# Reordering the FFN tail, the down-weight preparation and the first input load across the engine queues of a hand-synchronised decoder layer

A Trainium2 kernel in raw Bass, reviewed for correctness before it was run.

## The reference

~~~python
import numpy as np
import jax
import jax.numpy as jnp
def _softmax(x, axis=-1):
    return jax.nn.softmax(x, axis=axis)
def _gelu(x):
    return jax.nn.gelu(x, approximate=True)
def _silu(x):
    return jax.nn.silu(x)
def _sigmoid(x):
    return jax.nn.sigmoid(x)
def _layernorm(x, axis=-1, eps=1e-05):
    m = jnp.mean(x, axis=axis, keepdims=True)
    v = jnp.var(x, axis=axis, keepdims=True)
    return (x - m) / jnp.sqrt(v + eps)
def _scatter_add(tgt, idx, src, axis=0):
    return tgt.at[idx].add(src)
def _segment_sum(src, seg, n):
    return jax.ops.segment_sum(src, seg, n)
kernel_name = 'mk_decoder_preln_d1_seqx_r8_3325a3'
def setup_inputs(seed: int=0):
    np.random.seed(seed)
    _w = jnp.asarray
    def _rec_inputs():
        import jax
        import jax.numpy as jnp
        _rk = jax.random.key(seed)
        x = 0.5 + 0.2887 * jax.random.normal(jax.random.fold_in(_rk, 1), (4, 256, 256), jnp.float32)
        _lenS = 256 - jax.random.randint(jax.random.fold_in(_rk, 7), (4,), 0, max(1, 256 // 4) + 1, jnp.int32)
        _lenS2 = 256 - jax.random.randint(jax.random.fold_in(_rk, 8), (4,), 0, max(1, 256 // 4) + 1, jnp.int32)
        _ctx_512P = jax.random.normal(jax.random.fold_in(_rk, 11), (4, 16, 64), jnp.float32)
        _ctx_512c = jax.random.dirichlet(jax.random.fold_in(_rk, 511), 0.3 * jnp.ones((16,), jnp.float32), (4, 256))
        _ctx_512t = jnp.einsum('bsk,bkd->bsd', _ctx_512c, _ctx_512P)
        _ctx_512t = _ctx_512t * jax.lax.rsqrt(jnp.mean(jnp.square(_ctx_512t)) + 1e-12) * 0.953939
        ctx_512 = 7.22013e-05 + 1.00017 * (_ctx_512t + 0.3 * jax.random.normal(jax.random.fold_in(_rk, 611), (4, 256, 64), jnp.float32))
        _validS = jnp.arange(256)[None, :] < _lenS[:, None]
        _validS2 = jnp.arange(256)[None, :] < _lenS2[:, None]
        _causal = jnp.tril(jnp.ones((256, 256), dtype=bool))
        mask_SxS2_bk1 = jnp.broadcast_to(_validS2[0:1, :], (256, 256))
        mask_BxS2_bf0 = jnp.logical_not(jnp.ones((4, 256), dtype=bool))
        return (x, ctx_512, mask_SxS2_bk1, mask_BxS2_bf0)
    x, ctx_512, mask_SxS2_bk1, mask_BxS2_bf0 = _rec_inputs()
    def _L0_attn_setup():
        import jax, jax.numpy as jnp
        import numpy as np
        HID = 256
        HEADS = 16
        HD = HID // HEADS
        EPS = 1e-06
        def _heads(x, b, s):
            return x.reshape(b, s, HEADS, HD).transpose(0, 2, 1, 3)
        key = jax.random.key(seed)
        ks = jax.random.split(key, 9)
        s = 1.0 / np.sqrt(HID)
        return {'hidden_states': jax.random.normal(ks[0], (4, 512, HID), jnp.float32), 'q_w': jax.random.normal(ks[1], (HID, HID), jnp.float32) * s, 'q_b': jnp.zeros((HID,), jnp.float32), 'k_w': jax.random.normal(ks[2], (HID, HID), jnp.float32) * s, 'k_b': jnp.zeros((HID,), jnp.float32), 'v_w': jax.random.normal(ks[3], (HID, HID), jnp.float32) * s, 'v_b': jnp.zeros((HID,), jnp.float32), 'o_w': jax.random.normal(ks[4], (HID, HID), jnp.float32) * s, 'o_b': jnp.zeros((HID,), jnp.float32)}
    _L0_attn_all = _L0_attn_setup()
    _L0_attn_in = {k: v for k, v in _L0_attn_all.items() if k in ('q_w', 'q_b', 'k_w', 'k_b', 'v_w', 'v_b', 'o_w', 'o_b')}
    del _L0_attn_all
    def _L0_xattn_setup():
        import jax, jax.numpy as jnp
        import numpy as np
        B, S, H = (8, 256, 64)
        key = jax.random.key(seed)
        kq, kk, kqc, kwq, kwk = jax.random.split(key, 5)
        q = jax.random.normal(kq, (B, S, H), dtype=jnp.float32)
        k = jax.random.normal(kk, (B, S, H), dtype=jnp.float32)
        qc_score = jax.random.uniform(kqc, (B, S, S), dtype=jnp.float32)
        attn_mask = jnp.triu(jnp.ones((S, S), dtype=bool), k=1)
        key_padding_mask = jnp.zeros((B, S), dtype=bool)
        scale = 1.0 / np.sqrt(H)
        Wq = jax.random.normal(kwq, (H, H), dtype=jnp.float32) * scale
        Wk = jax.random.normal(kwk, (H, H), dtype=jnp.float32) * scale
        bq = jnp.zeros((H,), dtype=jnp.float32)
        bk = jnp.zeros((H,), dtype=jnp.float32)
        return {'q': q, 'k': k, 'attn_mask': attn_mask, 'key_padding_mask': key_padding_mask, 'qc_score': qc_score, 'Wq': Wq, 'bq': bq, 'Wk': Wk, 'bk': bk}
    _L0_xattn_all = _L0_xattn_setup()
    _L0_xattn_in = {k: v for k, v in _L0_xattn_all.items() if k in ('Wq', 'bq', 'Wk', 'bk')}
    del _L0_xattn_all
    def _L0_ffn_setup():
        import jax, jax.numpy as jnp
        import numpy as np
        HIDDEN = 256
        INTER = 1024
        SCALE = 64.0
        def fwht(x):
            orig_shape = x.shape
            n = orig_shape[-1]
            x = x.reshape(-1, n)
            h = 1
            while h < n:
                x = x.reshape(-1, n // (2 * h), 2, h)
                a, b = (x[:, :, 0, :], x[:, :, 1, :])
                x = jnp.stack([a + b, a - b], axis=2).reshape(-1, n)
                h *= 2
            return (x / jnp.sqrt(jnp.asarray(n, x.dtype))).reshape(orig_shape)
        key = jax.random.key(seed)
        ks = jax.random.split(key, 8)
        inp = jax.random.normal(ks[0], (4, 256, HIDDEN), dtype=jnp.float32)
        SU_ug = jnp.where(jax.random.bernoulli(ks[1], 0.5, (HIDDEN,)), 1.0, -1.0).astype(jnp.float32)
        SU_dp = jnp.where(jax.random.bernoulli(ks[2], 0.5, (INTER,)), 1.0, -1.0).astype(jnp.float32)
        Wscale_ug = jax.random.uniform(ks[3], (2 * INTER,), jnp.float32, 0.5, 1.5)
        Wscale_dp = jax.random.uniform(ks[4], (HIDDEN,), jnp.float32, 0.5, 1.5)
        W_up = jax.random.normal(ks[5], (INTER, HIDDEN), dtype=jnp.float32) * 0.02
        W_gate = jax.random.normal(ks[6], (INTER, HIDDEN), dtype=jnp.float32) * 0.02
        W_down = jax.random.normal(ks[7], (HIDDEN, INTER), dtype=jnp.float32) * 0.02
        return {'input': inp, 'SU_ug': SU_ug, 'SU_dp': SU_dp, 'Wscale_ug': Wscale_ug, 'Wscale_dp': Wscale_dp, 'W_up': W_up, 'W_gate': W_gate, 'W_down': W_down}
    _L0_ffn_all = _L0_ffn_setup()
    _L0_ffn_in = {k: v for k, v in _L0_ffn_all.items() if k in ('SU_ug', 'SU_dp', 'Wscale_ug', 'Wscale_dp', 'W_up', 'W_gate', 'W_down')}
    del _L0_ffn_all
    return {'x': x, 'ctx_512': ctx_512, 'mask_SxS2_bk1': mask_SxS2_bk1, 'mask_BxS2_bf0': mask_BxS2_bf0, 'L0_attn_q_w': _L0_attn_in['q_w'], 'L0_attn_q_b': _L0_attn_in['q_b'], 'L0_attn_k_w': _L0_attn_in['k_w'], 'L0_attn_k_b': _L0_attn_in['k_b'], 'L0_attn_v_w': _L0_attn_in['v_w'], 'L0_attn_v_b': _L0_attn_in['v_b'], 'L0_attn_o_w': _L0_attn_in['o_w'], 'L0_attn_o_b': _L0_attn_in['o_b'], 'L0_xattn_Wq': _L0_xattn_in['Wq'], 'L0_xattn_bq': _L0_xattn_in['bq'], 'L0_xattn_Wk': _L0_xattn_in['Wk'], 'L0_xattn_bk': _L0_xattn_in['bk'], 'L0_ffn_SU_ug': _L0_ffn_in['SU_ug'], 'L0_ffn_SU_dp': _L0_ffn_in['SU_dp'], 'L0_ffn_Wscale_ug': _L0_ffn_in['Wscale_ug'], 'L0_ffn_Wscale_dp': _L0_ffn_in['Wscale_dp'], 'L0_ffn_W_up': _L0_ffn_in['W_up'], 'L0_ffn_W_gate': _L0_ffn_in['W_gate'], 'L0_ffn_W_down': _L0_ffn_in['W_down']}
def reference(x, ctx_512, mask_SxS2_bk1, mask_BxS2_bf0, L0_attn_q_w, L0_attn_q_b, L0_attn_k_w, L0_attn_k_b, L0_attn_v_w, L0_attn_v_b, L0_attn_o_w, L0_attn_o_b, L0_xattn_Wq, L0_xattn_bq, L0_xattn_Wk, L0_xattn_bk, L0_ffn_SU_ug, L0_ffn_SU_dp, L0_ffn_Wscale_ug, L0_ffn_Wscale_dp, L0_ffn_W_up, L0_ffn_W_gate, L0_ffn_W_down):
    import jax
    import jax.numpy as jnp
    def _L0_attn_ref(hidden_states, q_w, q_b, k_w, k_b, v_w, v_b, o_w, o_b):
        import jax, jax.numpy as jnp
        import numpy as np
        HID = 256
        HEADS = 16
        HD = HID // HEADS
        EPS = 1e-06
        def _heads(x, b, s):
            return x.reshape(b, s, HEADS, HD).transpose(0, 2, 1, 3)
        b, s, _ = hidden_states.shape
        q = _heads(hidden_states @ q_w.T + q_b, b, s)
        k = _heads(hidden_states @ k_w.T + k_b, b, s)
        v = _heads(hidden_states @ v_w.T + v_b, b, s)
        qp = jax.nn.elu(q) + 1.0
        kp = jax.nn.elu(k) + 1.0
        kv = jnp.einsum('bhsd,bhse->bhde', kp, v)
        z = jnp.einsum('bhsd,bhd->bhs', qp, kp.sum(axis=2))[..., None]
        attn = jnp.einsum('bhsd,bhde->bhse', qp, kv) / (z + EPS)
        out = attn.transpose(0, 2, 1, 3).reshape(b, s, HID)
        return out @ o_w.T + o_b
    def _L0_xattn_ref(q, k, attn_mask, key_padding_mask, qc_score, Wq, bq, Wk, bk):
        import jax, jax.numpy as jnp
        import numpy as np
        B, S, H = (8, 256, 64)
        qp = jnp.einsum('bsh,oh->bso', q, Wq) + bq
        kp = jnp.einsum('bth,oh->bto', k, Wk) + bk
        scaling = jnp.asarray(float(H) ** (-0.5), dtype=qp.dtype)
        scores = jnp.einsum('bsh,bth->bst', qp, kp) * scaling
        scores = scores * qc_score
        mask = attn_mask[None, :, :] | key_padding_mask[:, None, :]
        scores = jnp.where(mask, -jnp.inf, scores)
        return jax.nn.softmax(scores, axis=-1)
    def _L0_ffn_ref(input, SU_ug, SU_dp, Wscale_ug, Wscale_dp, W_up, W_gate, W_down):
        import jax, jax.numpy as jnp
        import numpy as np
        HIDDEN = 256
        INTER = 1024
        SCALE = 64.0
        def fwht(x):
            orig_shape = x.shape
            n = orig_shape[-1]
            x = x.reshape(-1, n)
            h = 1
            while h < n:
                x = x.reshape(-1, n // (2 * h), 2, h)
                a, b = (x[:, :, 0, :], x[:, :, 1, :])
                x = jnp.stack([a + b, a - b], axis=2).reshape(-1, n)
                h *= 2
            return (x / jnp.sqrt(jnp.asarray(n, x.dtype))).reshape(orig_shape)
        n = SU_ug.shape[0]
        x = input.reshape(-1, n)
        x = fwht(x * SU_ug) / SCALE
        x_up = x @ W_up.T * (Wscale_ug[:INTER] * SCALE)
        x_gate = x @ W_gate.T * (Wscale_ug[INTER:] * SCALE)
        x = jax.nn.silu(x_gate) * x_up
        x = fwht(x * SU_dp) / SCALE
        x = x @ W_down.T * (Wscale_dp * SCALE)
        return x.reshape(input.shape)
    x = x + _L0_attn_ref(_layernorm(x, axis=-1), L0_attn_q_w, L0_attn_q_b, L0_attn_k_w, L0_attn_k_b, L0_attn_v_w, L0_attn_v_b, L0_attn_o_w, L0_attn_o_b)
    x = x + _L0_xattn_ref(ctx_512, ctx_512, mask_SxS2_bk1, mask_BxS2_bf0, _layernorm(x, axis=-1), L0_xattn_Wq, L0_xattn_bq, L0_xattn_Wk, L0_xattn_bk)
    x = x + _L0_ffn_ref(_layernorm(x, axis=-1), L0_ffn_SU_ug, L0_ffn_SU_dp, L0_ffn_Wscale_ug, L0_ffn_Wscale_dp, L0_ffn_W_up, L0_ffn_W_gate, L0_ffn_W_down)
    return x
_drawn_inputs = setup_inputs
def setup_inputs(seed=0):
    import zlib
    import numpy as np
    out = dict(_drawn_inputs(seed))
    spreads = {'L0_attn_q_b': (0.0, 0.8),
     'L0_attn_k_b': (0.0, 0.8),
     'L0_attn_v_b': (0.0, 0.1),
     'L0_attn_o_b': (0.0, 0.1),
     'L0_xattn_bq': (0.0, 0.8),
     'L0_xattn_bk': (0.0, 0.8)}
    factors = {'L0_attn_q_w': 3.333, 'L0_ffn_Wscale_dp': 3.316}
    for name, (base, spread) in spreads.items():
        noise = np.random.default_rng([zlib.crc32(name.encode()), seed]).standard_normal(out[name].shape)
        drawn = base * np.exp(spread * noise) if base else spread * noise
        out[name] = jnp.asarray(drawn.astype(out[name].dtype))
    for name, factor in factors.items():
        out[name] = (out[name] * factor).astype(out[name].dtype)
    return out
~~~

## The kernel before

This version passed the check below.

Parts that the change does not touch are left out, as marked.

~~~python
import concourse.bass as bass
import numpy as np
from concourse import mybir
from contextlib import ExitStack
F32 = mybir.dt.float32
F32R = mybir.dt.float32r
BF16 = mybir.dt.bfloat16
U8 = mybir.dt.uint8
ALU = mybir.AluOpType
ACT = mybir.ActivationFunctionType
AX = mybir.AxisListType
P = 128
BATCH, SEQ, HID = 4, 256, 256
CTX = 64
HD = 16
INTER = 1024
TOK = BATCH * SEQ
TILES = TOK // P
HALVES = 2
HT = TILES // HALVES
HTOK = TOK // HALVES
BPH = BATCH // HALVES
FB = HID // P
JB = INTER // P
CB = TOK // 512
LN_EPS = 1e-5
Z_EPS = 1e-6
BANKS = 8
WARM = 19
MASKED = 3.0e35
HIGHEST = 1.0e20
V_QB, V_SUG, V_SUD, V_WSUG, V_WSD, V_XB = 0, 2, 4, 12, 28, 30
V_COLS = 32
UG_ORDER = (0, 2, 1, 3)
TAIL_AT = {3: "x2T", 4: "x3T", 6: "xh"}
def hadamard(n):
    h = np.ones((1, 1), np.float32)
    while h.shape[0] < n:
        h = np.block([[h, h], [h, -h]])
    return h.astype(np.float32)
def schedule():
    order = [(("xnT", 0, 0), 0), (("xnT", 0, 1), 1), (("qp", 0), 2), (("kp", 0), 3), (("q", 0, 0), 4), (("q", 0, 1), 5),
             (("kv", 0), 6), (("kv", 1), 7), (("kv", 2), 0), (("kv", 3), 1), (("xnT", 1, 0), 4), (("xnT", 1, 1), 5),
             (("qp", 1), 2), (("kp", 1), 3), (("state", 0), 6), (("state", 1), 7), (("q", 1, 0), 0), (("q", 1, 1), 1),
             (("z", 0), 4), (("z", 1), 5), (("num", 0), 2), (("num", 1), 3), (("score", 0), 6), (("kv", 4), 7),
             (("kv", 5), 0), (("rz", 0), 1), (("rz", 1), 4), (("kv", 6), 5), (("kv", 7), 6), (("score", 1), 7),
             (("out", 0), 2), (("out", 1), 3), (("state", 2), 0), (("state", 3), 1), (("score", 2), 4),
             (("score", 3), 5), (("z", 2), 2), (("z", 3), 3), (("num", 2), 0), (("num", 3), 1),
             (("wd", 0), 6), (("wd", 1), 7), (("wd", 2), 4), (("wd", 3), 5), (("rz", 2), 2), (("rz", 3), 3),
             (("out", 2), 0), (("out", 3), 1),
             (("x3T", 0, 0), 2), (("x3T", 0, 1), 3), (("xh", 0, 0), 0), (("xh", 0, 1), 1)]
    for h in range(HALVES):
        for j in range(JB):
            order += [(("gate", h, j), 2 - 2 * (j % 2)), (("up", h, j), 3 - 2 * (j % 2))]
            if j == 2:
                order += [(("y", h, o), 4 + o) for o in range(FB)]
            if h == 0 and j == 2:
                order += [(("x2T", 0, f), 6 + f) for f in range(FB)]
            if h == 0 and j in TAIL_AT:
                order += [((TAIL_AT[j], 1, f), 6 + f) for f in range(FB)]
    return order
def decoder_kernel(nc, x, ctx_t, w_qkv, w_o, w_x, w_ug, w_d, vec, row, mask_ss, mask_key, const, out):
    order = schedule()
    bank_of, turn_of, uses = {}, {}, [0] * BANKS
    for group, bank in order:
        bank_of[group], turn_of[group] = bank, uses[bank]
        uses[bank] += 1
    stack = ExitStack()
    with stack:
        def sb(name, shape, dt=F32):
            return stack.enter_context(nc.sbuf_tensor(name, shape, dt))
        def sem(name):
            return stack.enter_context(nc.semaphore(name))
        xs = sb("x_res", [P, TILES, HID])
        wqkv = sb("wqkv", [P, 2, FB, 3 * HID], F32R)
        wo = sb("wo", [P, FB, HID])
        wx = sb("wx", [CTX, 2 * CTX])
        ctx_buf = sb("ctx_buf", [P, TOK])
        ctxT = ctx_buf[0:CTX, :]
        vecs = sb("vecs", [P, V_COLS])
        rows = sb("rows", [P, 3 * HID])
        HPB = P // HD
# ... lines 83 to 107 left out
        VW = P + 2
# ... lines 109 to 123 left out
        xs3 = sb("xs3", [P, 2, FB, HTOK], F32R)
        wd_raw = sb("wd_raw", [P, JB, HID])
        wd_alt = sb("wd_alt", [P, JB, HID])
        xh = sb("xh", [P, 2, HALVES, FB, HTOK], F32R)
        sg = eq
        wd_a, wd_b = wd_raw[:, :, :], wd_alt[:, :, :]
        qkv_raw = stage[:, :, :, :].rearrange("p a f n -> p (a f n)")[:, 0:FB * 3 * HID]\
            .rearrange("p (f n) -> p f n", f=FB)
        hsp = dpre[:, :, :, :].rearrange("p l (n r) o -> p l n (r o)", r=2)
        HR = 4
        x2T = score[:, :, :].rearrange("p (h f a) s -> p h f (a s)", h=HALVES, f=FB)
        bank = [stack.enter_context(nc.psum_tensor(f"bank{i}", [P, 512], F32)) for i in range(BANKS)]
        full = [sem(f"bank_full{i}") for i in range(BANKS)]
        read = [sem(f"bank_read{i}") for i in range(BANKS)]
        def B(*group):
            return bank[bank_of[group]]
        def wait_full(eng, *group):
            eng.wait_ge(full[bank_of[group]], turn_of[group] + 1)
        def read_of(*group):
            return read[bank_of[group]]
        def wait_read(eng, *group):
            eng.wait_ge(read[bank_of[group]], turn_of[group] + 1)
        ld = {n: sem("ld_" + n) for n in ("x0", "x1", "ctx", "wx", "qkv", "wo", "vec", "row", "cst", "mss", "mkey",
                                          "ug0", "ug1", "ug2", "ug3", "wd", "out0", "out1", "out2", "out3")}
        names = ("had_ready junk_ready w_hi w_lo mhalf_ready ones_ready mor mbias xb "
                 "stats1 aggr1 eps1 rstd1 xn1 stats2 aggr2 eps2 rstd2 stats3 aggr3 eps3 rstd3 xn3 "
                 "qkp_a qkp_d scores xnT_hi eq q kt ek rk kp z_spread z_inv "
                 "sx logit prob rsum x2 ug_hi ug_lo_v ug_lo_p fly fly_b fly_d pre_hi pre_lo wd_f wd_hi wd_lo wd_used "
                 "xs_hi xs_lo xh_hi xh_lo x2T silu h h_hi h_lo h_used y").split()
        s = {n: sem("s_" + n) for n in names}
        block = stack.enter_context(nc.Block())
        def h_slot_free(eng, n):
            m = n - HR
            if m >= 0 and m % JB == JB - 1:
                wait_full(eng, "y", m // JB, FB - 1)
            elif m >= 0:
                eng.wait_ge(s["h_used"], m + 1 - m // JB)
        @block.sync
        def _(sp):
            sp.dma_start(xs[:, 0:HT, :], x[:, 0:HT, :]).then_inc(ld["x0"], 16)
            sp.dma_start(qkv_raw, w_qkv).then_inc(ld["qkv"], 16)
            sp.dma_start(xs[:, HT:TILES, :], x[:, HT:TILES, :]).then_inc(ld["x1"], 16)
            sp.dma_start(wd_a, w_d).then_inc(ld["wd"], 16)
            sp.dma_start(rows[:, :], row.partition_broadcast(P)).then_inc(ld["row"], 16)
            sp.dma_start(mss[:, :, :], mask_ss).then_inc(ld["mss"], 16)
            sp.dma_start(mkey[:, :, :], mask_key.partition_broadcast(P)).then_inc(ld["mkey"], 16)
            sp.dma_start(wo[:, :, :], w_o).then_inc(ld["wo"], 16)
            for n, c in enumerate(UG_ORDER):
                if n < 2:
                    sp.wait_ge(s["w_hi"], 2)
                    sp.wait_ge(s["w_lo"], 2)
                else:
                    sp.wait_ge(s["ug_hi"], n - 1)
                    sp.wait_ge(s["ug_lo_v"], n - 1)
                sp.dma_start(stage[:, n % 2, :, :], w_ug[:, :, c * 512:(c + 1) * 512]).then_inc(ld[f"ug{n}"], 16)
            for h in range(HALVES):
                for o in range(FB):
                    wait_read(sp, "y", h, o)
                    sp.dma_start(out[:, o, h * HTOK:(h + 1) * HTOK], x2T[:, h, o, :]).then_inc(ld[f"out{FB * h + o}"], 16)
            for n in range(4):
                sp.wait_ge(ld[f"out{n}"], 16)
        @block.gpsimd
        def _(pool):
# ... lines 187 to 191 left out
            def rstd_of(n, h):
                pool.wait_ge(s[f"aggr{n}"], HT * (h + 1))
                a, z = h * HT, (h + 1) * HT
                g.tensor_scalar(veps[:, n - 1, a:z], mv[:, n - 1, a:z, 1], LN_EPS, None, ALU.add).then_inc(s[f"eps{n}"], 1)
                pool.wait_ge(s[f"eps{n}"], h + 1)
                g.tensor_tensor(rstd[:, n - 1, a:z], veps[:, n - 1, a:z], mhalf[:, a:z], ALU.pow).then_inc(s[f"rstd{n}"], 1)
            def add_ob(t):
                pool.wait_ge(s["xn1"], t + 1)
                g.tensor_tensor(xs[:, t, :], xs[:, t, :], rows[:, 2 * HID:3 * HID], ALU.add).then_inc(s["xb"], 1)
            def mask_bias():
                pool.wait_ge(s["mor"], 2)
                for i in range(SEQ // P):
                    g.tensor_tensor(mbias[:, i:TILES:2, :], bss[:, i:i + 1, :].to_broadcast([P, BATCH, SEQ]),
                                    bkey[:, :, :], ALU.add).then_inc(s["mbias"], 1)
            def ug_lo(n):
                c = UG_ORDER[n]
                pool.wait_ge(s["ug_hi"], n + 1)
                g.tensor_tensor(wug[:, 1, :, c * 512:(c + 1) * 512], stage[:, n % 2, :, :],
                                wug[:, 0, :, c * 512:(c + 1) * 512].bitcast(F32), ALU.subtract).then_inc(s["ug_lo_p"], 1)
            def pre_lo(n):
                part = slice(n * JB // 2, (n + 1) * JB // 2)
                pool.wait_ge(s["pre_hi"], n + 1)
                g.tensor_tensor(dpre[:, 1, part, :], wd_b[:, part, :], dpre[:, 0, part, :].bitcast(F32),
                                ALU.subtract).then_inc(s["pre_lo"], 1)
            def butterfly(stage_no, between=None):
                if stage_no:
                    pool.wait_ge(s["fly"], 2 * stage_no)
                src, dst = ((wd_a, wd_b), (wd_b, wd_a))[stage_no % 2]
                src, dst = (w.rearrange("p (u two v) o -> p u two (v o)", two=2, v=JB >> (stage_no + 1)) for w in (src, dst))
                g.tensor_tensor(dst[:, :, 0, :], src[:, :, 0, :], src[:, :, 1, :], ALU.add).then_inc(s["fly"], 1)
                if between:
                    between()
                g.tensor_tensor(dst[:, :, 1, :], src[:, :, 0, :], src[:, :, 1, :], ALU.subtract).then_inc(s["fly"], 1)
            rstd_of(1, 0)
            pool.wait_ge(ld["wd"], 16)
            butterfly(0, between=lambda: rstd_of(1, 1))
            butterfly(1)
            butterfly(2)
            pool.wait_ge(ld["row"], 16)
            for t in range(HT):
                add_ob(t)
            pre_lo(0)
            pre_lo(1)
            mask_bias()
            ug_lo(2)
            for t in range(HT, TILES):
                add_ob(t)
            rstd_of(2, 0)
            ug_lo(3)
            rstd_of(3, 0)
            rstd_of(2, 1)
            for n in range(HALVES * JB):
                pool.wait_ge(s["h_hi"], n + 1)
                h_slot_free(pool, n)
                g.tensor_tensor(hsp[:, 1, n % HR, :], sg[:, n % 2, :], hsp[:, 0, n % HR, :].bitcast(F32),
                                ALU.subtract).then_inc(s["h_lo"], 1)
                if n == 0:
                    rstd_of(3, 1)
        @block.scalar
        def _(act):
            a = nc.scalar
            act.dma_start(cst[:, :], const).then_inc(ld["cst"], 16)
            act.dma_start(ctxT[:, :], ctx_t).then_inc(ld["ctx"], 16)
            act.dma_start(wx[:, :], w_x).then_inc(ld["wx"], 16)
            act.dma_start(vecs[:, :], vec).then_inc(ld["vec"], 16)
            act.wait_ge(s["mhalf_ready"], 1)
            a.activation(exp_first[:, :], mhalf[:, :], ACT.Exp)
            def kp_evac(c):
                wait_full(act, "kp", c)
                a.activation(qkp[0:CTX, 1, c * 512:(c + 1) * 512], B("kp", c)[0:CTX, :], ACT.Identity,
                             bias=vecs[0:CTX, V_XB + 1:V_XB + 2]).then_inc(read_of("kp", c), 1)
            def w_hi(n):
                act.wait_ge(ld["qkv"], 16)
                cols = (slice(0, HID), slice(HID, 3 * HID))[n]
                a.copy(wqkv[:, 0, :, cols], qkv_raw[:, :, cols]).then_inc(s["w_hi"], 1)
            def xnT_hi(h):
# ... lines 268 to 270 left out
            def scores(b):
                wait_full(act, "score", b)
                a.mul(score[:, 2 * b:2 * b + 2, :].rearrange("p t s -> p (t s)"), B("score", b)[:, :],
                      -float(CTX) ** -0.5).then_inc(read_of("score", b), 1)
            def exp_q(h, m):
                n = FB * h + m
# ... lines 277 to 279 left out
                a.activation(eq[:, n % 2, :], B("q", h, m)[:, :], ACT.Exp,
                             bias=vecs[:, V_QB + m:V_QB + m + 1]).then_inc(s["eq"], 1)
            def exp_k(t):
                act.wait_ge(s["kt"], t + 1)
# ... lines 284 to 287 left out
            def z_spread(b):
# ... lines 289 to 291 left out
                a.copy(zr[:, b % 2, :].rearrange("p (n d) -> p n d", d=HD),
                       zi[:, 2 * b:2 * b + 2, :].rearrange("p t h -> p (t h)").unsqueeze(2)
                       .to_broadcast([P, 2 * FB * HPB, HD])).then_inc(s["z_spread"], 1)
            def rz_evac(b):
                wait_full(act, "rz", b)
                a.copy(zr[:, b % 2, :], B("rz", b)[:, :]).then_inc(read_of("rz", b), 1)
            def mask_value():
                act.wait_ge(ld["mss"], 16)
# ... lines 300 to 302 left out
            def wd_hi(n):
                wait_full(act, "wd", n)
                for i in range(2):
                    a.activation(wdh[:, 0, 2 * n + i, :], B("wd", n)[:, i * HID:(i + 1) * HID], ACT.Copy,
                                 scale=vecs[:, V_SUD + 2 * n + i:V_SUD + 2 * n + i + 1]).then_inc(s["wd_hi"], 1)
            def pre_hi(n):
                part = slice(n * JB // 2, (n + 1) * JB // 2)
                act.wait_ge(s["fly"], 6)
                a.copy(dpre[:, 0, part, :], wd_b[:, part, :]).then_inc(s["pre_hi"], 1)
            def ug_hi(n):
                c = UG_ORDER[n]
# ... lines 314 to 319 left out
            def x2T_evac(h):
                for f in range(FB):
                    wait_full(act, "x2T", h, f)
                    a.copy(x2T[:, h, f, :], B("x2T", h, f)[:, :]).then_inc(read_of("x2T", h, f), 1)
            def x3T_hi(h):
                for f in range(FB):
                    wait_full(act, "x3T", h, f)
                    if h:
                        wait_full(act, "xh", 0, 1)
                    a.activation(xs3[:, 0, f, :], B("x3T", h, f)[:, :], ACT.Copy,
                                 scale=vecs[:, V_SUG + f:V_SUG + f + 1]).then_inc(s["xs_hi"], 1)
            def xh_hi(h):
                for f in range(FB):
                    wait_full(act, "xh", h, f)
                    a.copy(xh[:, 0, h, f, :], B("xh", h, f)[:, :]).then_inc(s["xh_hi"], 1)
            w_hi(0)
            w_hi(1)
# ... lines 337 to 355 left out
            exp_k(4)
            exp_k(5)
            rz_evac(0)
            rz_evac(1)
            ug_hi(2)
            exp_k(6)
            exp_k(7)
            scores(1)
            ug_hi(3)
            scores(2)
            scores(3)
            for t in range(HT):
                prob(t)
            z_spread(2)
            z_spread(3)
            wd_hi(0)
            wd_hi(1)
            wd_hi(2)
            wd_hi(3)
            rz_evac(2)
            rz_evac(3)
            x3T_hi(0)
            xh_hi(0)
            for t in range(HT, TILES):
                prob(t)
            for h in range(HALVES):
                for j in range(JB):
                    n = JB * h + j
                    if n >= 2:
                        act.wait_ge(s["h_lo"], n - 1)
                    wait_full(act, "gate", h, j)
                    a.activation(sg[:, n % 2, :], B("gate", h, j)[:, :], ACT.Silu,
                                 scale=vecs[:, V_WSUG + JB + j:V_WSUG + JB + j + 1]).then_inc(read_of("gate", h, j), 1)
                    wait_read(act, "up", h, j)
                    h_slot_free(act, n)
                    a.copy(hsp[:, 0, n % HR, :], sg[:, n % 2, :]).then_inc(s["h_hi"], 1)
                    if h == 0 and j == 2:
                        x2T_evac(0)
                    if h == 0 and j in TAIL_AT:
                        {"x2T": x2T_evac, "x3T": x3T_hi, "xh": xh_hi}[TAIL_AT[j]](1)
        @block.vector
        def _(dve):
            v = nc.vector
            def norm_stats(n, t):
                v.bn_stats(st[:, t % 2, t, :], xs[:, t, :]).then_inc(s[f"stats{n}"], 1)
            def norm_aggr(n, t):
                dve.wait_ge(s[f"stats{n}"], t + 1)
                v.bn_aggr(mv[:, n - 1, t, :], st[:, t % 2, t, :]).then_inc(s[f"aggr{n}"], 1)
            def normalise(n, t):
                dve.wait_ge(s[f"rstd{n}"], t // HT + 1)
                if n == 1:
                    dve.wait_ge(s["aggr1"], t + 1)
                v.tensor_scalar(xn[:, t % HT, :], xs[:, t, :], mv[:, n - 1, t, 0:1], rstd[:, n - 1, t:t + 1],
                                ALU.subtract, ALU.mult).then_inc(s[f"xn{n}"], 1)
            def qp_evac(c):
                wait_full(dve, "qp", c)
                v.tensor_scalar(qkp[0:CTX, 0, c * 512:(c + 1) * 512], B("qp", c)[0:CTX, :],
                                vecs[0:CTX, V_XB:V_XB + 1], None, ALU.add).then_inc(read_of("qp", c), 1)
            def ln1_stats(h):
                dve.wait_ge(ld[f"x{h}"], 16)
                for t in range(h * HT, (h + 1) * HT):
                    norm_stats(1, t)
                for t in range(h * HT, (h + 1) * HT):
                    norm_aggr(1, t)
            def ln1(h):
                for t in range(h * HT, (h + 1) * HT):
                    normalise(1, t)
            def w_lo(n):
                dve.wait_ge(s["w_hi"], n + 1)
                cols = (slice(0, HID), slice(HID, 3 * HID))[n]
                v.tensor_tensor(wqkv[:, 1, :, cols], qkv_raw[:, :, cols], wqkv[:, 0, :, cols].bitcast(F32),
                                ALU.subtract).then_inc(s["w_lo"], 1)
            def ug_lo(n):
                c = UG_ORDER[n]
                dve.wait_ge(s["ug_hi"], n + 1)
                v.tensor_tensor(wug[:, 1, :, c * 512:(c + 1) * 512], stage[:, n % 2, :, :],
                                wug[:, 0, :, c * 512:(c + 1) * 512].bitcast(F32), ALU.subtract).then_inc(s["ug_lo_v"], 1)
            def xnT_lo(h):
                for f in range(FB):
                    dve.wait_ge(s["xnT_hi"], FB * h + f + 1)
                    v.tensor_tensor(xs3[:, 1, f, :], B("xnT", h, f)[:, :], xs3[:, 0, f, :].bitcast(F32),
                                    ALU.subtract).then_inc(read_of("xnT", h, f), 1)
            def elu_q(h, m):
                n = FB * h + m
                dve.wait_ge(s["eq"], n + 1)
                into = qT[:, m, h * HTOK:(h + 1) * HTOK]
                v.tensor_scalar(into, B("q", h, m)[:, :], vecs[:, V_QB + m:V_QB + m + 1], 0.0,
                                ALU.add, ALU.max).then_inc(read_of("q", h, m), 1)
                wait_read(dve, "q", h, m)
                v.scalar_tensor_tensor(into, eq[:, n % 2, :], 1.0, into, ALU.min, ALU.add).then_inc(s["q"], 1)
            def kv(t):
                wait_full(dve, "kv", t)
                if t >= 2:
                    dve.wait_ge(s["kp"], t - 1)
                v.tensor_tensor(kt[:, t % 2, :], B("kv", t)[:, 0:HID], rows[:, 0:HID], ALU.add).then_inc(s["kt"], 1)
                v.tensor_tensor(vx[:, t % HT, :, 0:P], B("kv", t)[:, HID:2 * HID].rearrange("p (g e) -> p g e", g=FB),
                                rows[:, HID:2 * HID].rearrange("p (g e) -> p g e", g=FB),
                                ALU.add).then_inc(read_of("kv", t), 1)
            def elu_k(t):
                dve.wait_ge(s["rk"], t + 1)
                v.scalar_tensor_tensor(kp[:, t % HT, :], ek[:, t % 2, :], 1.0, rk[:, t % 2, :],
                                       ALU.min, ALU.add).then_inc(s["kp"], 1)
            def diagonal(b):
                wait_full(dve, "state", b)
                got = B("state", b)[:, 0:FB * VW].rearrange("p (g e) -> p g e", g=FB)
                v.tensor_tensor(bd[:, b, :, :], got[:, :, 0:P], same_head.rearrange("p (g e) -> p g e", g=FB), ALU.mult)
                v.tensor_tensor(ks[:, b, :, :], got[:, :, P:P + 1].to_broadcast([P, FB, HPB]),
                                head_of.rearrange("p (g h) -> p g h", g=FB), ALU.mult).then_inc(read_of("state", b), 1)
            def z_inverse(b):
                wait_full(dve, "z", b)
                two = slice(2 * b, 2 * b + 2)
                v.tensor_scalar(ze[:, two, :].rearrange("p t h -> p (t h)"), B("z", b)[:, 0:2 * FB * HPB], Z_EPS, None,
                                ALU.add).then_inc(read_of("z", b), 1)
                wait_read(dve, "z", b)
                v.reciprocal(zi[:, two, :], ze[:, two, :]).then_inc(s["z_inv"], 1)
            def attend(b):
                wait_full(dve, "num", b)
                wait_read(dve, "rz", b)
                v.tensor_tensor(qT[:, :, b * SEQ:(b + 1) * SEQ], B("num", b)[:, :].rearrange("p (g s) -> p g s", g=FB),
                                zr[:, b % 2, :].rearrange("p (g s) -> p g s", g=FB), ALU.mult)\
                    .then_inc(read_of("num", b), 1)
            def add_attn(p):
                wait_full(dve, "out", p)
                dve.wait_ge(s["xb"], 2 * p + 2)
                v.tensor_tensor(xs[:, 2 * p:2 * p + 2, :], B("out", p)[:, :].rearrange("p (t d) -> p t d", t=2),
                                xs[:, 2 * p:2 * p + 2, :], ALU.add).then_inc(read_of("out", p), 1)
            def ln2(h):
                a, z = h * HT, (h + 1) * HT
# ... lines 484 to 488 left out
            def times_score(h):
                a, z = h * HT, (h + 1) * HT
                for t in range(a, z):
                    dve.wait_ge(s["aggr2"], t + 1)
                    wait_read(dve, "score", t // 2)
                    v.scalar_tensor_tensor(score[:, t, :], xs[:, t, :], mv[:, 1, t, 0:1], score[:, t, :],
                                           ALU.subtract, ALU.mult).then_inc(s["sx"], 1)
            def logits(h):
                a, z = h * HT, (h + 1) * HT
# ... lines 498 to 504 left out
            def softmax(h):
# ... lines 506 to 509 left out
                for t in range(a, z):
                    dve.wait_ge(s["rsum"], t + 1)
                    v.scalar_tensor_tensor(xs[:, t, :], score[:, t, :], rsum[:, t:t + 1], xs[:, t, :],
                                           ALU.mult, ALU.add).then_inc(s["x2"], 1)
                for t in range(a, z):
                    dve.wait_ge(s["x2"], t + 1)
                    norm_stats(3, t)
                for t in range(a, z):
                    norm_aggr(3, t)
            def ln3(h):
                for t in range(h * HT, (h + 1) * HT):
                    normalise(3, t)
            def x3T_lo(h):
                for f in range(FB):
                    dve.wait_ge(s["xs_hi"], FB * h + f + 1)
                    v.scalar_tensor_tensor(xs3[:, 1, f, :], B("x3T", h, f)[:, :], vecs[:, V_SUG + f:V_SUG + f + 1],
                                           xs3[:, 0, f, :].bitcast(F32), ALU.mult, ALU.subtract)\
                        .then_inc(read_of("x3T", h, f), 1)
            def xh_lo(h):
                for f in range(FB):
                    dve.wait_ge(s["xh_hi"], FB * h + f + 1)
                    v.tensor_tensor(xh[:, 1, h, f, :], B("xh", h, f)[:, :], xh[:, 0, h, f, :].bitcast(F32),
                                    ALU.subtract).then_inc(read_of("xh", h, f), 1)
            def wd_lo(n):
                dve.wait_ge(s["wd_hi"], 2 * n + 2)
                for i in range(2):
                    ins = v.scalar_tensor_tensor(
                        wdh[:, 1, 2 * n + i, :], B("wd", n)[:, i * HID:(i + 1) * HID],
                        vecs[:, V_SUD + 2 * n + i:V_SUD + 2 * n + i + 1], wdh[:, 0, 2 * n + i, :].bitcast(F32),
                        ALU.mult, ALU.subtract)
                ins.then_inc(read_of("wd", n), 1)
            ln1_stats(0)
            ln1(0)
            w_lo(0)
            xnT_lo(0)
            w_lo(1)
            dve.wait_ge(ld["vec"], 16)
            ln1_stats(1)
            qp_evac(0)
            dve.wait_ge(ld["cst"], 16)
            v.tensor_scalar(had_u[:, :], had, float(HID) ** -0.5, None, ALU.mult).then_inc(s["had_ready"], 1)
            v.tensor_scalar(had_m[:, :], had, -float(HID) ** -0.5, None, ALU.mult).then_inc(s["had_ready"], 1)
            v.tensor_scalar(had_d[:, :], had, float(INTER) ** -0.5, None, ALU.mult).then_inc(s["had_ready"], 1)
            elu_q(0, 0)
            elu_q(0, 1)
# ... lines 555 to 599 left out
            ln2(1)
            xh_lo(0)
            times_score(1)
            logits(1)
            for n in range(4):
                wd_lo(n)
            for h in range(HALVES):
                for j in range(JB):
                    n = JB * h + j
                    wait_read(dve, "gate", h, j)
                    wait_full(dve, "up", h, j)
                    v.scalar_tensor_tensor(sg[:, n % 2, :], B("up", h, j)[:, :], vecs[:, V_WSUG + j:V_WSUG + j + 1],
                                           sg[:, n % 2, :], ALU.mult, ALU.mult).then_inc(read_of("up", h, j), 1)
                    if n == 0:
                        softmax(1)
                    if n == 1:
                        ln3(1)
                    if h == 0 and j in TAIL_AT:
                        {"x2T": lambda h: None, "x3T": x3T_lo, "xh": xh_lo}[TAIL_AT[j]](1)
                for o in range(FB):
                    wait_full(dve, "y", h, o)
                    v.scalar_tensor_tensor(x2T[:, h, o, :], B("y", h, o)[:, :], vecs[:, V_WSD + o:V_WSD + o + 1],
                                           x2T[:, h, o, :], ALU.mult, ALU.add).then_inc(read_of("y", h, o), 1)
        @block.tensor
        def _(pe):
            mm = nc.tensor.matmul
            last_down = [0]
            def take(*group):
                if turn_of[group]:
                    pe.wait_ge(read_of(*group), turn_of[group])
                return B(*group)
            def done(ins, *group):
                ins.then_inc(full[bank_of[group]], 1)
            def project(name, c):
                dst = take(name, c)
                w = wx[:, 0:CTX] if name == "qp" else wx[:, CTX:2 * CTX]
                done(mm(dst[0:CTX, :], w, ctxT[:, c * 512:(c + 1) * 512], start=True, stop=True), name, c)
            def scores(b):
# ... lines 638 to 690 left out
            def attend(b):
# ... lines 692 to 695 left out
                done(ins, "num", b)
            def spread_z(b):
                pe.wait_ge(s["z_spread"], b + 1)
                dst = take("rz", b)
# ... lines 700 to 704 left out
            def o_proj(p):
# ... lines 706 to 711 left out
                done(ins, "out", p)
            def w_down(n):
                dst = take("wd", n)
                for part in range(2):
                    ins = mm(dst[:, :], had_d[:, :], dpre[:, part, 2 * n:2 * n + 2, :].rearrange("p n o -> p (n o)"),
                             start=(part == 0), stop=(part == 1))
                done(ins, "wd", n)
            def x2_turn(h):
                pe.wait_ge(s["x2"], HT * (h + 1))
                turn("x2T", h, xs[:, h * HT:(h + 1) * HT, :])
            def x3_turn(h):
                pe.wait_ge(s["xn3"], HT * (h + 1))
                turn("x3T", h, xn)
            def hadamard_x(h):
                for f in range(FB):
                    wait_read(pe, "x3T", h, f)
                for f in range(FB):
                    dst = take("xh", h, f)
                    for k in range(FB):
                        for part in range(2):
                            ins = mm(dst[:, :], (had_m if f and k else had_u)[:, :], xs3[:, part, k, :],
                                     start=(k == 0 and part == 0), stop=(k == FB - 1 and part == 1))
                    done(ins, "xh", h, f)
            PARTS = ((1, 0), (0, 1), (0, 0))
            def ffn_up(h, j):
                for name, at in (("gate", INTER), ("up", 0)):
                    dst = take(name, h, j)
                    for k in range(FB):
                        for i, (a, b) in enumerate(PARTS):
                            ins = mm(dst[:, :], wug[:, a, k, at + j * P:at + (j + 1) * P], xh[:, b, h, k, :],
                                     start=(k == 0 and i == 0), stop=(k == FB - 1 and i == 2))
                    done(ins, name, h, j)
            def ffn_down(h, j):
                n = JB * h + j
                pe.wait_ge(s["h_lo"], n + 1)
                for o in range(FB):
                    if j == 0:
                        take("y", h, o)
                    for i, (a, b) in enumerate(PARTS):
                        ins = mm(B("y", h, o)[:, :], wdh[:, a, j, o * P:(o + 1) * P], hsp[:, b, n % HR, :],
                                 start=(j == 0 and i == 0), stop=(j == JB - 1 and i == 2))
                    if j == JB - 1:
                        done(ins, "y", h, o)
                if j < JB - 1:
                    ins.then_inc(s["h_used"], 1)
            pe.wait_ge(s["junk_ready"], 1)
            for _ in range(WARM):
                mm(bank[BANKS - 1][:, :], junk[:, 0:P], junk[:, :], start=True, stop=True)
            pe.wait_ge(ld["cst"], 16)
            norm1(0)
# ... lines 762 to 783 left out
            kv_proj(5)
            spread_z(0)
            spread_z(1)
            kv_proj(6)
            kv_proj(7)
            scores(1)
            pe.wait_ge(ld["wo"], 16)
            o_proj(0)
            o_proj(1)
            state(2)
            state(3)
            scores(2)
            scores(3)
            z_sum(2)
            z_sum(3)
            attend(2)
            attend(3)
            pe.wait_ge(s["pre_lo"], 2)
            pe.wait_ge(s["had_ready"], 3)
            w_down(0)
            w_down(1)
            w_down(2)
            w_down(3)
            spread_z(2)
            spread_z(3)
            o_proj(2)
            x3_turn(0)
            o_proj(3)
            hadamard_x(0)
            pe.wait_ge(s["ug_lo_v"], 2)
            for f in range(FB):
                wait_read(pe, "xh", 0, f)
            for h in range(HALVES):
                if h:
                    for f in range(FB):
                        wait_read(pe, "xh", 1, f)
                for j in range(JB):
                    if h == 0 and j == JB // 2:
                        pe.wait_ge(s["ug_lo_p"], 2)
                    ffn_up(h, j)
                    if j == 2 and h == 0:
                        for n in range(4):
                            wait_read(pe, "wd", n)
                    if j >= 2:
                        ffn_down(h, j - 2)
                    if h == 0 and j == 2:
                        x2_turn(0)
                    if h == 0 and j in TAIL_AT:
                        {"x2T": x2_turn, "x3T": x3_turn, "xh": hadamard_x}[TAIL_AT[j]](1)
                ffn_down(h, JB - 2)
                ffn_down(h, JB - 1)
def kernel(**inputs):
    import concourse.bacc as _bacc
    from concourse.bass_utils import run_bass_kernel_spmd as _run
    a = {k: np.asarray(v) for k, v in inputs.items()}
    def blocks(w):
        return w.reshape(-1, P, w.shape[-1]).transpose(1, 0, 2)
    def columns(w):
        return w.reshape(-1, P).T
    zero = np.zeros((P - CTX, 2), np.float32)
    eye, ones = np.eye(P, dtype=np.float32), np.ones((HD, HD), np.float32)
    arrays = {
        "x": blocks(a["x"].reshape(TOK, HID)),
        "ctx_t": a["ctx_512"].reshape(TOK, CTX).T,
        "w_qkv": blocks(np.concatenate([a["L0_attn_q_w"], a["L0_attn_k_w"], a["L0_attn_v_w"]]).T),
        "w_o": blocks(a["L0_attn_o_w"].T),
# ... lines 850 to 858 left out
        "const": np.concatenate([eye, hadamard(P), np.tile(np.kron(np.eye(P // HD, dtype=np.float32), ones), (1, FB)),
                                 np.tile(np.kron(np.eye(P // HD, dtype=np.float32), ones[:, 0:1]), (1, FB))], 1),
# ... lines 861 to 863 left out
    for name, arr in arrays.items():
        arr = np.ascontiguousarray(arr)
        sent[f"in_{name}"] = arr
        args.append(nc.dram_tensor(f"in_{name}", arr.shape, mybir.dt.from_np(arr.dtype), kind="ExternalInput").ap())
    args.append(nc.dram_tensor("out_0", (P, FB, TOK), F32, kind="ExternalOutput").ap())
# ... lines 869 to 872 left out
~~~

## The change

The change shortens idle stretches in the decoder kernel. The first half of `x` arrives as two smaller loads, so LayerNorm statistics can start on the first two tiles sooner. The `rz` spread and evacuation move ahead of the down-weight work, and half of that work moves behind the first FWHT. The last two down-projections of half 0 now overlap half 1's first gate/up steps, and the vector engine takes over the final low-part subtraction.

~~~diff
--- before.py
+++ after.py
@@ -45,11 +45,11 @@
              (("z", 0), 4), (("z", 1), 5), (("num", 0), 2), (("num", 1), 3), (("score", 0), 6), (("kv", 4), 7),
              (("kv", 5), 0), (("rz", 0), 1), (("rz", 1), 4), (("kv", 6), 5), (("kv", 7), 6), (("score", 1), 7),
              (("out", 0), 2), (("out", 1), 3), (("state", 2), 0), (("state", 3), 1), (("score", 2), 4),
              (("score", 3), 5), (("z", 2), 2), (("z", 3), 3), (("num", 2), 0), (("num", 3), 1),
-             (("wd", 0), 6), (("wd", 1), 7), (("wd", 2), 4), (("wd", 3), 5), (("rz", 2), 2), (("rz", 3), 3),
-             (("out", 2), 0), (("out", 3), 1),
-             (("x3T", 0, 0), 2), (("x3T", 0, 1), 3), (("xh", 0, 0), 0), (("xh", 0, 1), 1)]
+             (("rz", 2), 2), (("rz", 3), 3), (("wd", 0), 6), (("wd", 1), 7), (("out", 2), 0),
+             (("x3T", 0, 0), 2), (("x3T", 0, 1), 3), (("out", 3), 1), (("xh", 0, 0), 0), (("xh", 0, 1), 1),
+             (("wd", 2), 4), (("wd", 3), 5)]
     for h in range(HALVES):
         for j in range(JB):
             order += [(("gate", h, j), 2 - 2 * (j % 2)), (("up", h, j), 3 - 2 * (j % 2))]
             if j == 2:
@@ -148,9 +148,9 @@
         names = ("had_ready junk_ready w_hi w_lo mhalf_ready ones_ready mor mbias xb "
                  "stats1 aggr1 eps1 rstd1 xn1 stats2 aggr2 eps2 rstd2 stats3 aggr3 eps3 rstd3 xn3 "
                  "qkp_a qkp_d scores xnT_hi eq q kt ek rk kp z_spread z_inv "
                  "sx logit prob rsum x2 ug_hi ug_lo_v ug_lo_p fly fly_b fly_d pre_hi pre_lo wd_f wd_hi wd_lo wd_used "
-                 "xs_hi xs_lo xh_hi xh_lo x2T silu h h_hi h_lo h_used y").split()
+                 "xs_hi xs_lo xh_hi xh_lo x2T silu h h_hi h_lo h_last h_used y").split()
         s = {n: sem("s_" + n) for n in names}
         block = stack.enter_context(nc.Block())
         def h_slot_free(eng, n):
             m = n - HR
@@ -159,9 +159,10 @@
             elif m >= 0:
                 eng.wait_ge(s["h_used"], m + 1 - m // JB)
         @block.sync
         def _(sp):
-            sp.dma_start(xs[:, 0:HT, :], x[:, 0:HT, :]).then_inc(ld["x0"], 16)
+            for part in (slice(0, HT // 2), slice(HT // 2, HT)):
+                sp.dma_start(xs[:, part, :], x[:, part, :]).then_inc(ld["x0"], 16)
             sp.dma_start(qkv_raw, w_qkv).then_inc(ld["qkv"], 16)
             sp.dma_start(xs[:, HT:TILES, :], x[:, HT:TILES, :]).then_inc(ld["x1"], 16)
             sp.dma_start(wd_a, w_d).then_inc(ld["wd"], 16)
             sp.dma_start(rows[:, :], row.partition_broadcast(P)).then_inc(ld["row"], 16)
@@ -239,9 +240,9 @@
             rstd_of(2, 0)
             ug_lo(3)
             rstd_of(3, 0)
             rstd_of(2, 1)
-            for n in range(HALVES * JB):
+            for n in range(HALVES * JB - 1):
                 pool.wait_ge(s["h_hi"], n + 1)
                 h_slot_free(pool, n)
                 g.tensor_tensor(hsp[:, 1, n % HR, :], sg[:, n % 2, :], hsp[:, 0, n % HR, :].bitcast(F32),
                                 ALU.subtract).then_inc(s["h_lo"], 1)
@@ -367,16 +368,16 @@
             for t in range(HT):
                 prob(t)
             z_spread(2)
             z_spread(3)
+            rz_evac(2)
+            rz_evac(3)
             wd_hi(0)
             wd_hi(1)
+            x3T_hi(0)
+            xh_hi(0)
             wd_hi(2)
             wd_hi(3)
-            rz_evac(2)
-            rz_evac(3)
-            x3T_hi(0)
-            xh_hi(0)
             for t in range(HT, TILES):
                 prob(t)
             for h in range(HALVES):
                 for j in range(JB):
@@ -411,10 +412,13 @@
                 wait_full(dve, "qp", c)
                 v.tensor_scalar(qkp[0:CTX, 0, c * 512:(c + 1) * 512], B("qp", c)[0:CTX, :],
                                 vecs[0:CTX, V_XB:V_XB + 1], None, ALU.add).then_inc(read_of("qp", c), 1)
             def ln1_stats(h):
-                dve.wait_ge(ld[f"x{h}"], 16)
                 for t in range(h * HT, (h + 1) * HT):
+                    if t == 0 or t == HT:
+                        dve.wait_ge(ld[f"x{h}"], 16)
+                    if t == HT // 2:
+                        dve.wait_ge(ld["x0"], 32)
                     norm_stats(1, t)
                 for t in range(h * HT, (h + 1) * HT):
                     norm_aggr(1, t)
             def ln1(h):
@@ -529,8 +533,13 @@
                 for f in range(FB):
                     dve.wait_ge(s["xh_hi"], FB * h + f + 1)
                     v.tensor_tensor(xh[:, 1, h, f, :], B("xh", h, f)[:, :], xh[:, 0, h, f, :].bitcast(F32),
                                     ALU.subtract).then_inc(read_of("xh", h, f), 1)
+            def add_y(h):
+                for o in range(FB):
+                    wait_full(dve, "y", h, o)
+                    v.scalar_tensor_tensor(x2T[:, h, o, :], B("y", h, o)[:, :], vecs[:, V_WSD + o:V_WSD + o + 1],
+                                           x2T[:, h, o, :], ALU.mult, ALU.add).then_inc(read_of("y", h, o), 1)
             def wd_lo(n):
                 dve.wait_ge(s["wd_hi"], 2 * n + 2)
                 for i in range(2):
                     ins = v.scalar_tensor_tensor(
@@ -615,12 +624,16 @@
                     if n == 1:
                         ln3(1)
                     if h == 0 and j in TAIL_AT:
                         {"x2T": lambda h: None, "x3T": x3T_lo, "xh": xh_lo}[TAIL_AT[j]](1)
-                for o in range(FB):
-                    wait_full(dve, "y", h, o)
-                    v.scalar_tensor_tensor(x2T[:, h, o, :], B("y", h, o)[:, :], vecs[:, V_WSD + o:V_WSD + o + 1],
-                                           x2T[:, h, o, :], ALU.mult, ALU.add).then_inc(read_of("y", h, o), 1)
+                    if n == JB + 1:
+                        add_y(0)
+            n = HALVES * JB - 1
+            dve.wait_ge(s["h_hi"], n + 1)
+            h_slot_free(dve, n)
+            v.tensor_tensor(hsp[:, 1, n % HR, :], sg[:, n % 2, :], hsp[:, 0, n % HR, :].bitcast(F32),
+                            ALU.subtract).then_inc(s["h_last"], 1)
+            add_y(1)
         @block.tensor
         def _(pe):
             mm = nc.tensor.matmul
             last_down = [0]
@@ -742,9 +755,12 @@
                                      start=(k == 0 and i == 0), stop=(k == FB - 1 and i == 2))
                     done(ins, name, h, j)
             def ffn_down(h, j):
                 n = JB * h + j
-                pe.wait_ge(s["h_lo"], n + 1)
+                if n == HALVES * JB - 1:
+                    pe.wait_ge(s["h_last"], 1)
+                else:
+                    pe.wait_ge(s["h_lo"], n + 1)
                 for o in range(FB):
                     if j == 0:
                         take("y", h, o)
                     for i, (a, b) in enumerate(PARTS):
@@ -797,20 +813,20 @@
             z_sum(2)
             z_sum(3)
             attend(2)
             attend(3)
+            spread_z(2)
+            spread_z(3)
             pe.wait_ge(s["pre_lo"], 2)
             pe.wait_ge(s["had_ready"], 3)
             w_down(0)
             w_down(1)
-            w_down(2)
-            w_down(3)
-            spread_z(2)
-            spread_z(3)
             o_proj(2)
             x3_turn(0)
             o_proj(3)
             hadamard_x(0)
+            w_down(2)
+            w_down(3)
             pe.wait_ge(s["ug_lo_v"], 2)
             for f in range(FB):
                 wait_read(pe, "xh", 0, f)
             for h in range(HALVES):
@@ -823,16 +839,17 @@
                     ffn_up(h, j)
                     if j == 2 and h == 0:
                         for n in range(4):
                             wait_read(pe, "wd", n)
-                    if j >= 2:
-                        ffn_down(h, j - 2)
+                    n = JB * h + j - 2
+                    if n >= 0:
+                        ffn_down(n // JB, n % JB)
                     if h == 0 and j == 2:
                         x2_turn(0)
                     if h == 0 and j in TAIL_AT:
                         {"x2T": x2_turn, "x3T": x3_turn, "xh": hadamard_x}[TAIL_AT[j]](1)
-                ffn_down(h, JB - 2)
-                ffn_down(h, JB - 1)
+            ffn_down(HALVES - 1, JB - 2)
+            ffn_down(HALVES - 1, JB - 1)
 def kernel(**inputs):
     import concourse.bacc as _bacc
     from concourse.bass_utils import run_bass_kernel_spmd as _run
     a = {k: np.asarray(v) for k, v in inputs.items()}
~~~

## The check

The check is the build for the chip, then a run in the instruction-level simulator with its race detector on. The run must end, and the outputs must be finite and agree with the reference within bounds. The ways it can end:

A. it passes
B. a data race: two accesses to the same memory (SBUF, PSUM or DRAM) that nothing orders, a PSUM bank conflict among them
C. a semaphore race: a wait that different increments can meet, or an increment or clear that is not ordered with a wait and can change what the wait sees
D. deadlock or hang: instructions wait on each other for ever, whether the build finds the cycle, the simulator stops, or the run times out
E. NaN or inf turns up in an output or on the way
F. wrong values: finite, but they differ from the reference by more than the check allows
G. a read of memory that was never written or still holds another tile's data, or an access out of bounds
H. the build refuses the kernel: no space, an operand or instruction that the hardware rules do not allow, or a check of the builder such as low-precision accumulation
I. the chip stops the program with an error

## The review, before the run

Constants: TILES = 8, HT = 4, JB = 8, HR = 4, FB = 2.

**First input load (least trusted).** SP now issues two DMAs back to back, for `xs[:, 0:2, :]` and `xs[:, 2:4, :]`. Both carry `.then_inc(ld["x0"], 16)`, and nothing waits between them. DVE waits for 16 at t == 0 and for 32 at t == 2.
- The 32 is sound, because it is the total of both DMAs.
- The 16 is not tied to the first DMA. The Trainium skill page "DMA: Bandwidth & Descriptors" says a DMA's 16 comes from separate engines finishing independently, and that one issuing queue does not complete its DMAs in order.
- With 10 counts from the first DMA and 6 from the second, the semaphore reads 16 while part of tiles 0 and 1 is missing. `norm_stats(1, 0)` would then read `xs[:, 0, :]` too early.
- The same page names this case and asks for one semaphore per transfer in flight.
- Nothing else orders DVE's first read behind the first DMA. Every other load shown has its own semaphore (`ug0` to `ug3`, `out0` to `out3`, `x1`). A detector that asks which increments can meet a wait should object here, early in the run.

**Bank schedule.** The moved entries keep the order within each bank:
- bank 0: num 2, out 2, xh
- bank 1: num 3, out 3, xh
- bank 2: z 2, rz 2, x3T; bank 3 likewise
- banks 6/7: kv 7 / score 1, then wd 0/1, then x2T
- banks 4/5: score 2/3, wd 2/3, y

Turn numbers therefore still match PE issue order.

**PE/ACT reorder.** PE runs spread_z 2/3, w_down 0/1, o_proj 2, x3_turn, o_proj 3, hadamard_x, w_down 2/3. ACT runs rz_evac 2/3, wd_hi 0/1, x3T_hi, xh_hi, wd_hi 2/3. The orders agree. DVE's `wd_lo` calls still follow `logits(1)`, and PE reaches `wait_read(pe, "wd", n)` only after `ffn_up(0, 2)`. No cycle found.

**`hsp` over `dpre`.** Slots 2 and 3 cover the blocks read by w_down 2/3. Those matmuls precede `ffn_up` on PE, and ACT has waited on their full signals in `wd_hi`. Safe.

**Delayed down-projection.** n = 8h + j − 2 gives (0,6) at (1,0), (0,7) at (1,1) and (1,0) at (1,2). The two trailing calls cover (1,6) and (1,7), so each block runs once.
- Slot waits: n = 10 needs `h_used` ≥ 7, met at (1,0). n = 11 needs y(0,1) full, met at (1,1). n = 12 needs `h_used` ≥ 8, met at (1,2).
- `add_y(0)` runs after n = 9, whose up group PE finishes before `ffn_down(0, 7)`. The take of y(1) at (1,2) then waits for that read. No deadlock.

**Final subtraction on DVE.** Pool now raises `h_lo` to 15. The largest waits are 14 on ACT (n = 15) and 15 on PE (n = 14).
- DVE waits for `h_hi` ≥ 16. That covers its own `sg` write, because ACT first waited for the up read.
- `h_slot_free(dve, 15)` needs `h_used` ≥ 11, which is 7 + 4 and arrives with `ffn_down(1, 3)`. That also orders Pool's n = 11 write and PE's read of the same slot.
- `h_last` has one increment and one wait.

**Output.** `x2T` is evacuated by ACT long before y fills, and SP still waits on `read_of("y", h, o)`. Safe.

**Space, numerics, build.** There are about 137 semaphores against 256 on the core, of which some are reserved. The arithmetic and dtypes are unchanged, the same subtraction merely moves from Pool to DVE, and the slices are legal. The elided aliases cannot be inspected, but the moved down-weight writes come later than before relative to the rz and x3T work.

The FFN and schedule changes hold up. The shared `ld["x0"]` with a partial wait does not. A detector could report it as a data race on `xs`, but the direct fault is a wait that either DMA's increments can meet.

A 13%, B 8%, C 74%, D 2%, E 0.5%, F 1%, G 1%, H 0.5%, I 0%

Forecast: C

## The result

The version failed with a semaphore race.

~~~text
SemaphoreRace: DVE (I-447) waits for semaphore $116 ld_x0 >= 16, which can be met by SP (I-52) (incremented it to 16) and also by SP (I-53) (incremented it to 32): on hardware the wait may pass after either.
~~~

## The repair

A later version passed the same check. Against the failing version:

~~~diff
--- before.py
+++ after.py
@@ -137,37 +137,37 @@
         read = [sem(f"bank_read{i}") for i in range(BANKS)]
         def B(*group):
             return bank[bank_of[group]]
         def wait_full(eng, *group):
             eng.wait_ge(full[bank_of[group]], turn_of[group] + 1)
         def read_of(*group):
             return read[bank_of[group]]
         def wait_read(eng, *group):
             eng.wait_ge(read[bank_of[group]], turn_of[group] + 1)
-        ld = {n: sem("ld_" + n) for n in ("x0", "x1", "ctx", "wx", "qkv", "wo", "vec", "row", "cst", "mss", "mkey",
+        ld = {n: sem("ld_" + n) for n in ("x0", "x0_rest", "x1", "ctx", "wx", "qkv", "wo", "vec", "row", "cst", "mss", "mkey",
                                           "ug0", "ug1", "ug2", "ug3", "wd", "out0", "out1", "out2", "out3")}
         names = ("had_ready junk_ready w_hi w_lo mhalf_ready ones_ready mor mbias xb "
                  "stats1 aggr1 eps1 rstd1 xn1 stats2 aggr2 eps2 rstd2 stats3 aggr3 eps3 rstd3 xn3 "
                  "qkp_a qkp_d scores xnT_hi eq q kt ek rk kp z_spread z_inv "
                  "sx logit prob rsum x2 ug_hi ug_lo_v ug_lo_p fly fly_b fly_d pre_hi pre_lo wd_f wd_hi wd_lo wd_used "
                  "xs_hi xs_lo xh_hi xh_lo x2T silu h h_hi h_lo h_last h_used y").split()
         s = {n: sem("s_" + n) for n in names}
         block = stack.enter_context(nc.Block())
         def h_slot_free(eng, n):
             m = n - HR
             if m >= 0 and m % JB == JB - 1:
                 wait_full(eng, "y", m // JB, FB - 1)
             elif m >= 0:
                 eng.wait_ge(s["h_used"], m + 1 - m // JB)
         @block.sync
         def _(sp):
-            for part in (slice(0, HT // 2), slice(HT // 2, HT)):
-                sp.dma_start(xs[:, part, :], x[:, part, :]).then_inc(ld["x0"], 16)
+            sp.dma_start(xs[:, 0:HT // 2, :], x[:, 0:HT // 2, :]).then_inc(ld["x0"], 16)
+            sp.dma_start(xs[:, HT // 2:HT, :], x[:, HT // 2:HT, :]).then_inc(ld["x0_rest"], 16)
             sp.dma_start(qkv_raw, w_qkv).then_inc(ld["qkv"], 16)
             sp.dma_start(xs[:, HT:TILES, :], x[:, HT:TILES, :]).then_inc(ld["x1"], 16)
             sp.dma_start(wd_a, w_d).then_inc(ld["wd"], 16)
             sp.dma_start(rows[:, :], row.partition_broadcast(P)).then_inc(ld["row"], 16)
             sp.dma_start(mss[:, :, :], mask_ss).then_inc(ld["mss"], 16)
             sp.dma_start(mkey[:, :, :], mask_key.partition_broadcast(P)).then_inc(ld["mkey"], 16)
             sp.dma_start(wo[:, :, :], w_o).then_inc(ld["wo"], 16)
             for n, c in enumerate(UG_ORDER):
                 if n < 2:
@@ -411,19 +411,19 @@
             def qp_evac(c):
                 wait_full(dve, "qp", c)
                 v.tensor_scalar(qkp[0:CTX, 0, c * 512:(c + 1) * 512], B("qp", c)[0:CTX, :],
                                 vecs[0:CTX, V_XB:V_XB + 1], None, ALU.add).then_inc(read_of("qp", c), 1)
             def ln1_stats(h):
                 for t in range(h * HT, (h + 1) * HT):
                     if t == 0 or t == HT:
                         dve.wait_ge(ld[f"x{h}"], 16)
                     if t == HT // 2:
-                        dve.wait_ge(ld["x0"], 32)
+                        dve.wait_ge(ld["x0_rest"], 16)
                     norm_stats(1, t)
                 for t in range(h * HT, (h + 1) * HT):
                     norm_aggr(1, t)
             def ln1(h):
                 for t in range(h * HT, (h + 1) * HT):
                     normalise(1, t)
             def w_lo(n):
                 dve.wait_ge(s["w_hi"], n + 1)
                 cols = (slice(0, HID), slice(HID, 3 * HID))[n]
~~~

## Which parts matter

Each of these was run through the same check:

- only the part of the repair at lines 146 to 146 (from `ld = {n: sem("ld_" + n) for n in ("x0", "x1", "ctx", "wx", "qkv", "wo"`) of the failing version: failed with a semaphore race, as before
- the repair without its part at lines 163 to 164 (from `for part in (slice(0, HT // 2), slice(HT // 2, HT)):`) of the failing version: failed with a semaphore race, as before
- the repair without its part at lines 420 to 420 (from `dve.wait_ge(ld["x0"], 32)`) of the failing version: deadlocked ("DeadlockException: Deadlock detected! / simulate(): machine quiescent with 39 timeline(s) still parked — deadlock: /   core 0 I-100: parked on DeviceAcquire { device: Engine { engine: Pool, component: WAIT_STAGE }, role: OTHER, parts: DeviceParts { mask: 65535, mode: 0 } }")

## Why

**The fault.** SP loads the first half of `x` in two DMAs and puts both on one semaphore:

`for part in (slice(0, HT // 2), slice(HT // 2, HT)):`
`sp.dma_start(xs[:, part, :], x[:, part, :]).then_inc(ld["x0"], 16)`

With HT = 4 the loop has two trips, one for tiles 0 and 1 and one for tiles 2 and 3. Each adds 16, and SP waits for nothing between them. DVE then reads in two steps. At t == 0 it runs `dve.wait_ge(ld[f"x{h}"], 16)`, and at t == 2 it runs `dve.wait_ge(ld["x0"], 32)`.

**The message.** In the printed code the loop's two trips are the only increments of `ld["x0"]`, and the t == 0 wait of `ln1_stats(0)` is its only wait for 16. At t == HT the same line waits on `x1`. So the two SP instructions, I-52 and I-53, are the two loads, and I-447 is the t == 0 wait. In the simulated order they took the semaphore to 16 and to 32. The tool objects that on hardware a wait for 16 may pass after either, because both DMAs are in flight and nothing orders their completions. If the second load supplied some or all of the 16, `norm_stats(1, 0)` could read `xs[:, 0, :]` before all of it had arrived.

The wait for 32 is not ambiguous: it is the sum of both loads and needs each of them in full. Before the change there was one load, one increment of 16 and one wait for 16, so the value had one meaning.

**The repair.** It has three parts, and they work only together.
- The list of `ld` names gains `"x0_rest"`. This only declares a semaphore. Run alone, it failed with the same race. The other two lines index that name, so they need it.
- The loop becomes two statements, and the second ends in `.then_inc(ld["x0_rest"], 16)`. This removes the race, since only the load of tiles 0 and 1 can now bring `x0` to 16. The repair without it failed with the same race.
- The wait at t == 2 becomes `dve.wait_ge(ld["x0_rest"], 16)`. The repair without it deadlocked. In code order, SP issues the two loads first, and `x0` then ends at 16. DVE passes t == 0 and stands at t == 2 waiting for `x0` >= 32, which no increment supplies. It therefore never reaches `norm_aggr`. Pool, at `rstd_of(1, 0)`, needs `aggr1` >= 4 from DVE. The message shows I-100 parked on acquiring the Pool engine's wait stage but does not say which wait holds that stage.

This cures the fault and does not merely silence the check. Each wait now has one producer, and its full count means that producer's bytes have landed. The early start on tiles 0 and 1 is kept.

**Not involved.** The new order of `rz`, `wd`, `x3T` and `xh`, the delayed `ffn_down`, `add_y`, and the DVE subtraction on `h_last` are all unchanged in the version that passed.

**Not settled.** The run stopped on the race, so it does not show whether the simulated values were right. Dropping the early wait and waiting for 32 at t == 0 would also leave one meaning for the count (not run), at the cost of the early start.

## On a chip

Yes, it could do harm: the Trainium skill page "DMA: Bandwidth & Descriptors" says a DMA's engines finish independently, and that with two in-flight DMAs on one semaphore a wait can be filled by the later one's early completions; stale partitions were seen this way on trn2. Here DVE could take statistics from parts of tiles 0 and 1 of `xs` that have not landed, which could give wrong values without an error. No chip run of this kernel is shown.

## The review in hindsight

The review was right in both letter and place. The deciding step was to ask what the partial count means: "The 16 is not tied to the first DMA." It then gave a mixture that meets the wait, 10 counts from one load and 6 from the other. It also separated the sound wait for 32 from the unsound wait for 16, and the wait for 16 is the one the message names. Choosing C over B rested on the direct fault being a wait that either DMA's increments can meet, and the message says that.

Its clearance of the bank schedule and the FFN tail also held, since the passing version keeps them unchanged.

One side figure does not match the printed code. It states "about 137 semaphores against 256". The printed lines give 8 `full`, 8 `read`, 20 `ld` and 64 in `names`, which is 100. Both figures are under the limit, so nothing turned on it.

## What to carry to other kernels

When one load is split so that a consumer can start sooner, look at every wait below the new total. If both pieces are in flight on one semaphore, a partial count does not say which piece has landed, and issue order on one queue does not help. Give each piece its own semaphore and wait for its full 16. Move the increment and the matching wait together: here moving only the increment left a wait for 32 that could never be met, and the run deadlocked.
